# A change to a kernel

A Trainium2 kernel in Tile. Each change is traced through the code before it is run; then its result is given, and at the end why.

## The inputs

The reference program's inputs, by name, type and shape:

~~~text
x: float32 [2, 2048, 512]
ctx_1024: float32 [2, 77, 512]
L0_attn_W_in: float32 [1552, 512]
L0_attn_conv_w: float32 [1536, 4]
L0_attn_conv_b: float32 [1536]
L0_attn_A_param: float32 [16]
L0_attn_dt_bias: float32 [16]
L0_attn_W_out: float32 [512, 512]
L0_xattn_q_w: float32 [512, 512]
L0_xattn_q_b: float32 [512]
L0_xattn_k_w: float32 [512, 512]
L0_xattn_k_b: float32 [512]
L0_xattn_v_w: float32 [512, 512]
L0_xattn_v_b: float32 [512]
L0_xattn_o_w: float32 [512, 512]
L0_xattn_o_b: float32 [512]
L0_ffn_slot_query: float32 [1, 16, 512]
L0_ffn_d_Wq: float32 [512, 512]
L0_ffn_d_Wk: float32 [512, 512]
L0_ffn_d_Wv: float32 [512, 512]
L0_ffn_d_Wo: float32 [512, 512]
L0_ffn_d_bq: float32 [512]
L0_ffn_d_bk: float32 [512]
L0_ffn_d_bv: float32 [512]
L0_ffn_d_bo: float32 [512]
L0_ffn_c_Wq: float32 [512, 512]
L0_ffn_c_Wk: float32 [512, 512]
L0_ffn_c_Wv: float32 [512, 512]
L0_ffn_c_Wo: float32 [512, 512]
L0_ffn_c_bq: float32 [512]
L0_ffn_c_bk: float32 [512]
L0_ffn_c_bv: float32 [512]
L0_ffn_c_bo: float32 [512]
L0_ffn_e_ln_g: float32 [16, 512]
L0_ffn_e_ln_b: float32 [16, 512]
L0_ffn_e_W1: float32 [16, 512, 2048]
L0_ffn_e_b1: float32 [16, 2048]
L0_ffn_e_Wg: float32 [16, 512, 2048]
L0_ffn_e_bg: float32 [16, 2048]
L0_ffn_e_W2: float32 [16, 2048, 512]
L0_ffn_e_b2: float32 [16, 512]
~~~

## The kernel

This version passes the check below. Parts that the changes do not touch are left out, as marked.

~~~python
from contextlib import ExitStack
import numpy as np
import concourse.bass as bass
import concourse.tile as tile
from concourse import mybir
from concourse._compat import with_exitstack
FP = mybir.dt.float32
FR = mybir.dt.float32r
AF = mybir.ActivationFunctionType
ALU = mybir.AluOpType
AX = mybir.AxisListType
PSUM = bass.MemoryType.PSUM
B, T, D, H, DH = 2, 2048, 512, 16, 32
S = 77
NE, FF = 16, 2048
SCRATCH = 1024
NL = 3
EPS = 1e-5
TB = 256
NT = T // TB
RS = float(1.0 / np.sqrt(np.float32(DH)))
V_CW, V_CB, V_DTB, V_A = 0, 48, 60, 61
V_QB, V_KB, V_DQ, V_DK, V_DV, V_CQ, V_CK, V_CV, V_DO = 62, 66, 70, 74, 78, 82, 86, 90, 94
NV = 98
C_ID, C_TRI, C_BLK, C_NEG, C_PRE, C_HALF, C_SUM4, C_SEL = 0, 128, 256, 384, 464, 592, 720, 752
NC_ = C_SEL + 256
# ... lines 27 to 61 left out
def weave(flows, depth, lag):
    flows = list(flows)
    live, since = [], lag
    while flows or live:
        if flows and len(live) < depth and (since >= lag or not live):
            live.append(flows.pop(0))
            since = 0
# ... lines 69 to 74 left out
TUNED = {'plan': [['W', ['x2_transposed', 3, 1], 'V', 'G'], ['V', 'W', 'G', ['scaled', 0, 0]],
# ... lines 76 to 78 left out
          ['V', ['x1_transposed', 0, 1], ['o_proj', 2, 1], 'L', 'G', 'W', ['collect', 3]]],
 'E': {'uf': 2,
# ... lines 81 to 88 left out
       'x2': 0,
       'syl': 2,
       'g1': 0,
       'g0': 0,
       'd1': 2,
       'g2': 1,
       'xob': 2},
# ... lines 96 to 102 stand in the diff
 'fzt': 5,
 'fot': 3,
 'fp': 5,
 'fph': 2,
 'lead': 2,
 'beats': 8,
 'ord': 1,
# ... lines 110 to 162 left out
 'head': [['load', 0], ['scaled', 0, 0], ['out_proj', 0, 0], ['load', 1], ['scaled', 0, 1], ['scaled', 1, 0], ['x1_transposed', 0, 0],
# ... lines 164 to 169 left out
          ['values', 0, 1, 1], ['values', 0, 1, 2], ['values', 0, 1, 3], ['x2_transposed', 0, 0], ['gather', 1, 0, 0], ['weigh', 1, 0, 2],
          ['values', 1, 0, 0], ['out_proj', 2, 1], ['gather', 1, 0, 1], ['load', 3], ['values', 1, 0, 1], ['weigh', 1, 0, 3], ['o_proj', 0, 1],
          ['x1_transposed', 2, 1], ['gather', 1, 0, 2], ['x2_transposed', 0, 1], ['weigh', 1, 1, 0], ['values', 1, 0, 2], ['gather', 1, 0, 3],
          ['scaled', 3, 0], ['values', 1, 0, 3], ['weigh', 1, 1, 1], ['gather', 1, 1, 0], ['out_proj', 3, 0], ['weigh', 1, 1, 2], ['queries', 2, 0],
          ['gather', 1, 1, 1], ['values', 1, 1, 0], ['dispatch', 0], ['o_proj', 1, 0], ['queries', 2, 1], ['weigh', 1, 1, 3], ['gather', 1, 1, 2]],
 'drain': [['values', 12, 1, 1], ['gather', 12, 1, 3], ['values', 12, 1, 2], ['weigh', 13, 0, 0], ['scaled', 14, 1], ['x2_transposed', 12, 0],
           ['values', 12, 1, 3], ['weigh', 13, 0, 1], ['p_transposed', 11], ['gather', 13, 0, 0], ['x1_transposed', 14, 0], ['weigh', 13, 0, 2],
           ['values', 13, 0, 0], ['out_proj', 14, 1], ['gather', 13, 0, 1], ['values', 13, 0, 1], ['x1_transposed', 14, 1], ['load', 15],
           ['o_proj', 12, 1], ['gather', 13, 0, 2], ['weigh', 13, 1, 0], ['weigh', 13, 0, 3], ['weigh', 13, 1, 1], ['values', 13, 0, 2],
           ['collect', 11], ['x2_transposed', 12, 1], ['gather', 13, 0, 3], ['gather', 13, 1, 0], ['values', 13, 0, 3], ['scaled', 15, 0],
           ['out_proj', 15, 0], ['gather', 13, 1, 1], ['weigh', 13, 1, 2], ['values', 13, 1, 0], ['dispatch', 12], ['queries', 14, 0],
           ['weigh', 13, 1, 3], ['gather', 13, 1, 2], ['scaled', 15, 1], ['o_proj', 13, 0], ['queries', 14, 1], ['values', 13, 1, 1],
           ['gather', 13, 1, 3], ['values', 13, 1, 2], ['weigh', 14, 0, 0], ['x2_transposed', 13, 0], ['p_transposed', 12], ['values', 13, 1, 3],
           ['weigh', 14, 0, 1], ['gather', 14, 0, 0], ['weigh', 14, 0, 2], ['values', 14, 0, 0], ['out_proj', 15, 1], ['x1_transposed', 15, 0],
           ['gather', 14, 0, 1], ['values', 14, 0, 1], ['x1_transposed', 15, 1], ['o_proj', 13, 1], ['gather', 14, 0, 2], ['weigh', 14, 0, 3],
           ['collect', 12], ['x2_transposed', 13, 1], ['weigh', 14, 1, 0], ['gather', 14, 0, 3], ['values', 14, 0, 2], ['values', 14, 0, 3],
           ['weigh', 14, 1, 1], ['queries', 15, 0], ['gather', 14, 1, 0], ['gather', 14, 1, 1], ['weigh', 14, 1, 2], ['dispatch', 13],
# ... lines 187 to 197 stand in the diff
 'pld': '1111111111111111',
 'lse': '00000000',
 'x2': 2,
 'zt': 2,
 'qb': 2}
@with_exitstack
def tile_decoder(ctx, tc, a, out, dbg=None, upto=9, opt=None):
    nc = tc.nc
    dbg = dbg or {}
    opt = opt or TUNED
    pe, act, dve, pool = nc.tensor, nc.scalar, nc.vector, nc.gpsimd
    def mm(o, l, r, start, stop, **kw):
        return pe.matmul(o, lhsT=l, rhs=r, start=start, stop=stop, **kw)
    def cp(e, o, i):
        (act.copy, dve.tensor_copy, pool.tensor_copy)[e](o, i)
# ... lines 213 to 215 left out
    def split(hi, lo, src, lo_eng=None, hi_eng=0):
        cp(hi_eng, hi, src)
        (lo_eng or dve).tensor_tensor(lo, src, hi, ALU.subtract)
    def three(o, lh, ll, rh, rl, nk=4):
        n = 0
        for k in range(nk):
            for l, r in ((lh, rh), (lh, rl), (ll, rh)):
                mm(o, l(k), r(k), n == 0, n == 3 * nk - 1)
                n += 1
# ... lines 225 to 227 left out
    const = ctx.enter_context(tc.tile_pool(name="const", bufs=1, side="left"))
    cst = const.tile([128, NC_], FP, name="cst")
    vec = const.tile([128, NV], FP, name="vec")
    nc.scalar.dma_start(vec, a["vec"])
    ident = cst[:, C_ID:C_ID + 128]
# ... lines 233 to 238 left out
    keep = ctx.enter_context(tc.tile_pool(name="keep", bufs=1, side="left"))
    L = [keep.tile([128, 2], FP, name=f"L{b}") for b in range(B)]
    ML = [keep.tile([128, 2], FP, name=f"M{b}") for b in range(B)]
    sT = {}
    for nm in ("sqT", "egT", "ebT", "b2T"):
        sT[nm] = keep.tile([128, 4, 16], FP, name=nm + "s")
# ... lines 245 to 247 left out
    kq_, o_ = (mid.enter_context(tc.tile_pool(name=nm, bufs=1, side="right")) for nm in ("kq", "ob"))
    kqh = kq_.tile([128, 4, 256], FR, name="kqh")
    kql = kq_.tile([128, 4, 256], FR, name="kql")
    cb = kq_.tile([128, 2], FP, name="cb")
# ... lines 252 to 258 left out
    with ExitStack() as st:
        class Pools:
            def __init__(self, prefix, groups, **kw):
                self.of = {}
                for n, tags in enumerate(groups):
                    pool_ = st.enter_context(tc.tile_pool(name=f"{prefix}{n}", bufs=1, **kw))
                    self.of.update((t, pool_) for t in tags.split())
            def tile(self, shape, dt, name, tag=None, bufs=1):
                return self.of[tag or name].tile(shape, dt, tag=tag or name, bufs=bufs, name=name)
        sb = Pools("a_sb", ("xt xh xl raw t1 hi lo dec e0", "BcE CE XE", "XO", "BcO", "CO",
                            "wtok wdt one chalf offs halo ut xw ssb Bt gm BS CS sw ctxT kst vb qs"), side="right")
        ps = Pools("a_ps", ("sps", "pj", "p", "u"), space=PSUM)
        dr = st.enter_context(tc.tile_pool(name="a_dr", bufs=1, space=bass.MemoryType.DRAM))
# ... lines 272 to 363 left out
        def setup():
# ... lines 365 to 381 left out
            for b in range(B):
                for h in range(2):
# ... lines 384 to 386 left out
                    for r in range(4):
                        sr = slice(32 * r, 32 * r + 32)
# ... lines 389 to 402 left out
            for h in range(2):
# ... lines 404 to 411 left out
                for r in range(4):
                    sr = slice(32 * r, 32 * r + 32)
# ... lines 414 to 439 left out
        def project(i):
# ... lines 441 to 443 left out
            for nm in ("Bc", "C", "X"):
                cv[nm] = sb.tile([128, 4, TB], FP, tag=nm + "EO"[i % 2], bufs=1, name=nm)
            for q, nm in ((1, "Bc"), (0, "C"), (2, "X")):
                assert q == 1 or ("wi", q, 3) in ready_
                for mp in range(2):
# ... lines 449 to 452 left out
                    for j in range(2):
                        ms = slice((mp * 2 + j) * 128, (mp * 2 + j) * 128 + 128)
# ... lines 455 to 476 left out
                if q < 2:
                    scr[nm] = dr.tile([2, D, TB], FR, tag=nm, bufs=3, name="scr" + nm)
# ... lines 479 to 497 left out
        def scan_ready(c):
            i = c // 2
            cv = cvs[i][0]
            Bc, X = cv["Bc"], cv["X"]
# ... lines 502 to 589 left out
        first = first_operands()
# ... lines 591 to 594 left out
        for i in range(1, NT - 1):
            emit(SEQ.get("s%d" % i) or SEQ.get("s") or spread(("S", 16), ("P", 12), ("U", 3), ("V", 2)), "SP",
                 S=chain(scan(2 * i - 1), scan(2 * i)), P=project(i + 1), **later)
        emit(SEQ.get("l") or spread(("S", 16), ("W", 3)) + "S" * 8, "SWUV",
             S=chain(scan(2 * NT - 3), scan(2 * NT - 2), scan(2 * NT - 1)), W=next_weights(), **later)
# ... lines 600 to 604 left out
    zp_ = zst.enter_context(tc.tile_pool(name="zp", bufs=1, side="left", reuse_waits="tile"))
    Z = [zp_.tile([128, 2, D], FP, name=f"Z{b}") for b in range(B)]
    (wo_h, wo_l), (qw_h, qw_l), (ow_h, ow_l) = (state[nm] for nm in ("W_outT", "q_w", "o_w"))
    def stats(pool_, z, p=128, tg=""):
# ... lines 609 to 620 left out
    with ExitStack() as st:
        psb = {tag: st.enter_context(tc.tile_pool(name="b_" + tag, bufs=n, space=PSUM, reuse_waits="tile"))
               for tag, n in (("y", 1), ("mm", 2), ("tr", 2), ("sc", 2))}
        sbq, sb1, sb0 = (st.enter_context(tc.tile_pool(name=nm, bufs=1, side="right", reuse_waits="tile"))
                         for nm in ("b_q", "b_x1T", "b_in"))
        sbz, sbx, sb = (st.enter_context(tc.tile_pool(name=nm, bufs=1, side="right", reuse_waits="tile"))
                        for nm in ("b_zt", "b_x1", "b_sb"))
        sb2 = st.enter_context(tc.tile_pool(name="b_sb2", bufs=1, side="right", reuse_waits="tile"))
        def PT(tag, shape=(128, 512), bufs=2):
            return psb[tag].tile(list(shape), FP, tag=tag, bufs=bufs, name=tag)
        def hi_lo(tag, shape, bufs=1):
            pl = {"yy": sb0, "x1T": sb1, "q": sbq}[tag] if tag in ("yy", "x1T", "q") else sb2 if tag in ("x2", "x2T", "dt") else sb
            return (pl.tile(shape, FR, tag=tag + "h", bufs=bufs, name=tag + "h"),
                    pl.tile(shape, FR, tag=tag + "l", bufs=bufs, name=tag + "l"))
        def transposed(src, th, tl, s):
            tp = PT("tr")
            for k in range(4):
                pe.transpose(tp[:, k * 128:k * 128 + 128], src[:, k * 128:k * 128 + 128], ident)
            tv = tp.rearrange("p (k t) -> p k t", t=128)
# ... lines 640 to 645 stand in the diff
            for s in range(2):
                t0 = i * TB + s * 128
                g = t0 // 512
                xt = sb0.tile([128, D], FP, tag="xt", bufs=opt.get("xt", 3), name="xt")
                nc.sync.dma_start(xt, a["x"][b, t0:t0 + 128, :])
                ut = sb0.tile([128, 4, 128], FP, tag="ut", bufs=opt.get("utb", 2), name="ut")
                nc.sync.dma_start(ut, Ud[i][:, :, s * 128:s * 128 + 128])
# ... lines 653 to 656 left out
                ts[n]["ld", s] = (xt, ut, fb)
        def scaled(n, s):
            xt, ut, fb = ts[n]["ld", s]
            (act, dve, pool)[EN.get('uf', 1)].tensor_tensor(ut, ut, fb, ALU.mult)
            yh, yl = hi_lo("yy", [128, 4, 128], opt.get("yyb", 2))
            split(yh, yl, ut, (act, dve, pool)[EN.get('syl', 2)], EN.get('syh', 0))
            ts[n]["yy", s] = (yh, yl)
        def out_proj(n, s):
            xt = ts[n].pop(("ld", s))[0]
            yh, yl = ts[n].pop(("yy", s))
# ... lines 667 to 687 left out
        def queries(n, mp):
# ... lines 689 to 691 left out
            for q in range(2):
                m = mp * 2 + q
                ms = slice(m * 128, m * 128 + 128)
# ... lines 695 to 700 left out
        def weigh(n, s, hg):
            b, i = divmod(n, NT)
            ss = slice(s * 128, s * 128 + 128)
            if hg == 0:
                ts[n]["mx", s] = (sb.tile([128, 16], FP, tag="mx", bufs=2, name="mx"),
# ... lines 706 to 712 left out
            sv = sc[:, 0:4 * S].rearrange("p (r s) -> p r s", s=S)
            if i == 0 and s == 0:
                sm = sb.tile([128, 4, S], FP, tag="pp", bufs=opt.get("pp", 5), name="sm")
                dve.tensor_tensor(sm, sv, cst[:, C_NEG:C_NEG + S].unsqueeze(1).to_broadcast([128, 4, S]), ALU.add)
                sv = sm
# ... lines 718 to 729 left out
            (act, dve, pool)[EN.get('d%d' % hg, 2)].tensor_tensor(pp, pp, den[:, h4].unsqueeze(2).to_broadcast([128, 4, S]), ALU.mult)
            ts[n]["pp", s, hg] = pp
        def gather(n, s, hg):
            pp = ts[n].pop(("pp", s, hg))
            pt = sb.tile([S, 4, 128], FP, tag="pt", bufs=opt.get("pt", 3), name="pt")
            tp = PT("tr")
            for r in range(4):
                pe.transpose(tp[0:S, r * 128:r * 128 + 128], pp[:, r, :], ident)
            cp(EN.get('g%d' % hg, 1 - hg % 2), pt, tp[0:S, :].rearrange("p (r t) -> p r t", t=128))
            ts[n]["pt", s, hg] = pt
        def values(n, s, hg):
            b = n // NT
            if hg == 0:
                ts[n]["y", s] = PT("y", bufs=1)
            yp = ts[n]["y", s]
            pt = ts[n].pop(("pt", s, hg))
            for r in range(4):
# ... lines 747 to 761 stand in the diff
            x2 = sb2.tile([128, D], FP, tag="x2", bufs=opt.get("x2b", 2), name="x2")
            if EN.get('x2', 0) == 0:
                act.activation(x2, zt, AF.Identity, bias=rs[:, 1:2], scale=rs[:, 0:1])
            else:
                (act, dve, pool)[EN.get('x2', 0)].tensor_scalar(x2, zt, rs[:, 0:1], rs[:, 1:2], ALU.mult, ALU.add)
# ... lines 767 to 832 stand in the diff
                    if it == "L":
                        op_ = ("load", p + 1)
                    elif isinstance(it, str):
                        k = 8 * p + q8 - {"W": 0, "V": LV, "G": LG}[it]
                        n, s = (k // 8 - 2, 1) if k % 8 < 4 else (k // 8 - 1, 0)
                        op_ = ({"W": "weigh", "V": "values", "G": "gather"}[it], n, s, k % 4)
                    else:
                        op_ = (it[0], p - it[1], *it[2:])
                    if 0 <= op_[1] < N:
                        yield op_
        ops = [("load", 0)]
        for p in range(N + 5):
            ops.extend(period(p))
        done = set()
        def needs(f, n, *a_):
# ... lines 848 to 858 left out
            if f == "gather":
                return [x("weigh", *a_)]
            if f == "values":
                return [x("gather", *a_)] + [x("values", a_[0], k) for k in range(a_[1])]
            if f == "o_proj":
                return [x("values", a_[0], 3), x("x1_transposed", *a_)]
            if f == "x2_transposed":
                return [x("o_proj", *a_)] + [x("x2_transposed", 0)] * a_[0]
            if f == "dispatch":
                return [x("x2_transposed", 0), x("x2_transposed", 1)] + ([("dispatch", n - 1)] if n % NT else [])
            if f == "p_transposed":
                return [x("dispatch")]
            if f == "collect":
                return [x("p_transposed")] + ([("collect", n - 1)] if n % NT else [])
            return []
        H, R = opt.get("nh", 60), opt.get("nr", 110)
        if opt.get("head"):
# ... lines 876 to 891 stand in the diff
                nc.sync.dma_start(dbg["L"][b], L[b])
    mid.close()
    if upto <= 2:
        return
    slot = ctx.enter_context(tc.tile_pool(name="slot", bufs=1, side="right", reuse_waits="tile"))
    hT = slot.tile([128, 4, 32], FP, name="hT")
    bb = slot.tile([128, 512 + opt.get("pad", 72)], FP, name="bb")[:, 0:512]
    nc.scalar.dma_start(bb, a["bb"])
    oT = slot.tile([128, 4, 32], FP, name="oT")
    slabs = {c: ctx.enter_context(tc.tile_pool(name="ew" + c, bufs=1, side="right", reuse_waits="tile")) for c in "012"}
    est = ctx.enter_context(ExitStack())
    esb = est.enter_context(tc.tile_pool(name="e_sb", bufs=1, side="right", reuse_waits="tile"))
    cst_ = ExitStack()
# ... lines 905 to 919 stand in the diff
                if tag == "mm":
                    tag, bufs = f"mm{turn_[0]}", 1
                    turn_[0] ^= 1
                return psb[tag].tile(shape, dt, tag=tag, bufs=bufs, name=name)
        count, last = [0], {}
        first = opt.get("first", "AB674501892GH3JIFEDC")
        held = {}
        order, kept = first, {12 * (NE - NL): "0", 12 * NE + 1: "1", 12 * NE + 2: "2"}
        while len(order) < 12 * NE + 3:
            n, free = len(order), "6745018923"
# ... lines 930 to 932 left out
            order += kept.get(n) or min(free, key=order.rfind)
        def slab(c, shape):
            return slabs[c].tile(shape, FP, tag="ew" + c, bufs=1, name="ew" + c)
        def weights(src, shape=[128, HW]):
            t = slab(order[count[0]], shape)
            count[0] += 1
            last["dma"] = nc.sync.dma_start(t, src)
            return t
        def load(e, names=("e_W1", "e_Wg", "e_W2"), most=99):
            for nm in names:
                v = a[nm][e] if nm == "e_W2" else a[nm][e].rearrange("(p k) f -> p (k f)", k=4)
                for k in range(4):
                    h = held.setdefault(e, {})
                    if (nm, k) not in h and most > 0:
# ... lines 947 to 988 stand in the diff
            return v.rearrange("p (b s) -> p b s", s=16).unsqueeze(1).to_broadcast([128, 4, B, 16])
        dve.tensor_tensor(o1T, op, over_slots(sT["sqT"]), ALU.add)
        def mean(v):
            part = sb.tile([128, 32], FP, tag="part", bufs=2, name="part")
            dve.tensor_reduce(part, v.rearrange("p j b s -> p (b s) j"), AX.X, ALU.add)
            mp = ps.tile([128, 32], FP, tag="mm", bufs=2, name="mp")
            mm(mp, mean_w, part, True, True)
# ... lines 996 to 999 left out
        dve.tensor_tensor(hc, o1T, over_features(mv), ALU.subtract)
# ... lines 1001 to 1005 left out
        act.activation(rs, vp, AF.Ln, bias=epsc)
        act.activation(rs, rs, AF.Exp, scale=-0.5)
# ... lines 1008 to 1018 left out
    if upto <= 3:
        cst_.close()
        return
    Qc = []
    if True:
        qst = ExitStack()
        yac = ps.tile([128, 512], FP, tag="y", bufs=1, name="yac")
        tail = {}
        def beat(e, at):
            if e >= NE - NL:
                n = tail["n"] = tail.get("n", -1) + 1
                b0, b1 = opt.get("b0", 0), opt.get("b1", 22)
                k = [max(0, min(1, (i - b0) / (b1 - b0))) * 3 * NT for i in (n, n + 1)]
                with tc.issue_after(at.ins):
                    for _ in range(int(k[1]) - int(k[0])):
# ... lines 1034 to 1040 stand in the diff
                    for i in range(4):
                        at = mm(up[32 * i:32 * i + 32, :], hT[:, k, :],
                                wt[nm, k][:, i * 512:i * 512 + 512], k == 0, k == 3)
                    if k == 0:
                        for i in range(4):
# ... lines 1046 to 1057 stand in the diff
            aT = esb.tile([128, 4, 4, 32], FP, tag="aT", bufs=3, name="aT")
            pool.memset(aT, 0.0)
            for b in range(B):
                dve.tensor_copy(aT[:, :, :, 16 * b + e], tp[:, :, :, 16 * b + e])
            yield
            for i in range(4):
                for c in range(4):
# ... lines 1065 to 1068 left out
        def to_features(src, th, tl, s, tp):
            for k in range(4):
                pe.transpose(tp[:, k * 128:k * 128 + 128], src[:, k * 128:k * 128 + 128], ident)
            split(th[:, :, s * 128:s * 128 + 128], tl[:, :, s * 128:s * 128 + 128], tp.rearrange("p (k t) -> p k t", t=128))
        def query_room():
            qcp = ctx.enter_context(tc.tile_pool(name="qcp", bufs=1, side="left", reuse_waits="tile"))
            Qc.extend(qcp.tile([128, 4, T], FP, name=f"Qc{b}") for b in range(B))
            for nm in ("c_Wk", "c_Wv"):
                bd[nm] = qcp.tile([128, 4, B, 4, 16], FP, name=nm + "d")
                pool.memset(bd[nm], 0.0)
            qsb = qst.enter_context(tc.tile_pool(name="q_sb", bufs=1, side="left", reuse_waits="tile"))
# ... lines 1080 to 1082 left out
                wr = qsb.tile([128, D], FP, tag="x2", bufs=2, name="wr")
# ... lines 1084 to 1086 left out
        def queries(room, units, PS):
            qsb, cqh, cql = room
            for u in units:
# ... lines 1090 to 1092 left out
                for s in range(2):
                    x2 = qsb.tile([128, D], FP, tag="x2", bufs=2, name="x2")
# ... lines 1095 to 1097 left out
                for mp in range(2):
                    qq = PS("mm", (128, 2, TB))
                    for q in range(2):
                        ms = slice((mp * 2 + q) * 128, (mp * 2 + q) * 128 + 128)
# ... lines 1102 to 1108 left out
        def experts():
            for e in range(NE):
# ... lines 1111 to 1114 left out
                elif e == NE - 1:
                    load(e)
                    for_ = last["dma"].ins
                    with tc.issue_after(for_):
                        cw["c_Wv"] = weights(a["c_Wv"].rearrange("(p k) m -> p k m", k=4), [128, 4, D])
                    with tc.issue_after(last["dma"].ins):
                        cw["c_Wo"] = weights(rows_of("c_Wo"), [128, 4, D])
                yield from expert(e)
        cw, bd = {}, {}
        eg_ = experts()
        for _ in range(8):
            next(eg_)
        dve.tensor_tensor(oT.rearrange("p k (b s) -> p k b s", s=16), o1T,
                          sT["b2T"].unsqueeze(2).to_broadcast([128, 4, B, 16]), ALU.add)
        cst_.close()
        zst.close()
# ... lines 1131 to 1149 stand in the diff
            for m in range(4):
                mm(tp[:, m, :], kr[m // 2][:, m % 2 * 128:m % 2 * 128 + 128], cst[:, C_SUM4:C_SUM4 + 32], True, True)
            return tp.rearrange("p m (b s) -> p m b s", s=16)
        def by_heads(dst, src, cv, n):
            for r in range(4):
                sr = slice(32 * r, 32 * r + 32)
                dve.tensor_tensor(dst(sr, r), src(sr), vec[sr, cv:cv + 4].unsqueeze(2).unsqueeze(3).to_broadcast([32, 4, B, n]), ALU.add)
        side_ = queries(room, range(B * NT), PE_)
        NS_ = 4 * (NE - NL - 2)
        for n in range(NS_):
            next(eg_)
            for _ in range((n + 1) * 6 * B * NT // (NS_ - opt.get("qe", 2)) - n * 6 * B * NT // (NS_ - opt.get("qe", 2))):
                next(side_, None)
        for _ in side_:
            pass
        qst.close()
# ... lines 1166 to 1174 stand in the diff
            return n // NT, n % NT * TB
        def early():
            for g in range(B * NT // 2):
                b, t0 = where(2 * g)
                mx_.append(epp.tile([128, 4, 16], FP, name=f"mx{g}"))
                sum_.append(epp.tile([128, 4, 16], FP, name=f"sm{g}"))
                es = [esp.tile([128, 512], FP, tag=f"es{m}", bufs=1, name="es") for m in range(2)]
                for m in range(2):
                    lp = PE_("mm", (128, 512))
                    for q in range(2):
                        mm(lp[64 * q:64 * q + 64, :], bd["c_Wk"][:, 2 * m + q, b].rearrange("p r s -> p (r s)"),
# ... lines 1186 to 1188 left out
                for h in range(2):
                    sc = PE_("tr", (128, 2, 16, 16))
# ... lines 1191 to 1217 left out
    with ExitStack() as st:
        sb = st.enter_context(tc.tile_pool(name="f_sb", bufs=1, side="right", reuse_waits="tile"))
        psf = {tag: st.enter_context(tc.tile_pool(name="f_" + tag, bufs=n, space=PSUM, reuse_waits="tile"))
               for tag, n in (("o", opt.get("fo", 4)), ("sc", 2), ("tr", 2))}
        def PT(tag, shape):
            tag = "o" if tag == "mm" else tag
            return psf[tag].tile(list(shape), FP, tag=tag, bufs={"o": opt.get("fo", 4)}.get(tag, 2), name="f" + tag)
# ... lines 1225 to 1248 left out
        def last_slots(g):
# ... lines 1250 to 1253 left out
            ls = sb.tile([128, 512], FP, tag="ls", bufs=2, name="ls")
            cp(int(opt.get("lse", "01010101")[g]), ls, lp)
            live["l", g] = ls
        def factors(g):
            ls = live.pop(("l", g))
# ... lines 1259 to 1294 left out
        def turn(n):
            xr, p = live[n]
            tp = PT("tr", (128, 2, 2, 128))
# ... lines 1298 to 1310 left out
        def finish(n):
# ... lines 1312 to 1328 left out
            e.tensor_scalar(sq, sq, -0.5 / D, -0.5 * EPS, ALU.mult, ALU.add)
            e.tensor_tensor(t, sq, r, ALU.mult)
            e.tensor_tensor(t, t, r, ALU.mult)
            if e is pool:
# ... lines 1333 to 1337 left out
            for s in range(2):
                e = int(opt.get("ote", "2" * 32)[2 * n + s])
                if e == 0:
                    act.activation(ot[:, s, :], zt[:, s, :], AF.Identity, bias=mean[:, s:s + 1], scale=r[:, s:s + 1])
                else:
                    engs[e].tensor_scalar(ot[:, s, :], zt[:, s, :], r[:, s:s + 1], mean[:, s:s + 1], ALU.mult, ALU.add)
                if n == B * NT - 1:
# ... lines 1345 to 1355 stand in the diff
                slot_outputs(b, m)
        def split_of(b):
            for m in range(2):
                split_outputs(b, m)
        if opt.get("vaf", 1):
            by_heads(lambda sr, r: bd["c_Wv"][sr, :, :, r, :], lambda sr: vt_[sr], V_CV, 16)
            after(("lt", 0), values_of, 0)
# ... lines 1363 to 1369 left out
        for n in range(B * NT + 2):
# ... lines 1371 to 1420 left out
~~~

## The check

Each version is built for the chip and then run in the instruction-level simulator with its race detector on. The run must end, and the outputs must be finite and agree with the reference within bounds. A version can fail by a data race, a semaphore race, a deadlock, NaN or inf, wrong values, a read of memory that it has not written, or a refusal by the build. The simulator fills memory that was never written with NaN and refuses most reads of bytes that still belong to an earlier tile. Tile gives a tile its slot at its first write; tiles of one tag take their slots in the order in which the code first writes them, while other ready work may be reordered; a deadlock over slots is found when the kernel is built.

## Change 1, to the kernel above

~~~diff
--- before.py
+++ after.py
@@ -96,7 +96,7 @@
  'lg': 1,
  'lv': 2,
  'dv': [1, 3],
- 'first': 'ABCD067451892GH3JIFEKLM',
+ 'first': 'ABCD06745981I3JK2GHFELM',
  'defer': 1,
  'ppb': 1,
  'xr': 3,
@@ -187,11 +187,15 @@
            ['values', 14, 1, 0], ['weigh', 14, 1, 3], ['o_proj', 14, 0], ['queries', 15, 1], ['gather', 14, 1, 2], ['values', 14, 1, 1],
            ['gather', 14, 1, 3], ['values', 14, 1, 2], ['x2_transposed', 14, 0], ['values', 14, 1, 3], ['weigh', 15, 0, 0], ['p_transposed', 13],
            ['weigh', 15, 0, 1], ['o_proj', 14, 1], ['gather', 15, 0, 0], ['weigh', 15, 0, 2], ['values', 15, 0, 0], ['gather', 15, 0, 1],
-           ['weigh', 15, 0, 3], ['gather', 15, 0, 2], ['x2_transposed', 14, 1], ['values', 15, 0, 1], ['collect', 13], ['weigh', 15, 1, 0],
-           ['weigh', 15, 1, 1], ['values', 15, 0, 2], ['weigh', 15, 1, 2], ['gather', 15, 0, 3], ['values', 15, 0, 3], ['gather', 15, 1, 0],
-           ['gather', 15, 1, 1], ['dispatch', 14], ['values', 15, 1, 0], ['weigh', 15, 1, 3], ['o_proj', 15, 0], ['gather', 15, 1, 2],
-           ['values', 15, 1, 1], ['gather', 15, 1, 3], ['x2_transposed', 15, 0], ['values', 15, 1, 2], ['values', 15, 1, 3], ['p_transposed', 14],
-           ['o_proj', 15, 1], ['collect', 14], ['x2_transposed', 15, 1], ['dispatch', 15], ['p_transposed', 15], ['collect', 15]],
+           ['weigh', 15, 0, 3], ['gather', 15, 0, 2], ['x2_transposed', 14, 1], ['values', 15, 0, 1], ['collect', 13]],
+ 'last': [['weigh', 15, 1, 0], ['weigh', 15, 1, 1], ['values', 15, 0, 2], ['weigh', 15, 1, 2], ['gather', 15, 0, 3], ['weigh', 15, 1, 3],
+          ['gather', 15, 1, 0], ['slot_scores', 14, 0], ['halves', 14, 1], ['values', 15, 0, 3], ['gather', 15, 1, 1], ['slot_scores', 14, 1],
+          ['values', 15, 1, 0], ['gather', 15, 1, 2], ['values', 15, 1, 1], ['o_part', 15, 0, 0], ['o_part', 15, 0, 1],
+          ['gather', 15, 1, 3], ['o_part', 15, 0, 2], ['values', 15, 1, 2], ['o_part', 15, 0, 3], ['values', 15, 1, 3],
+          ['slot_weights', 14, 0], ['slot_weights', 14, 1], ['o_part', 15, 1, 0], ['o_part', 15, 1, 1], ['o_part', 15, 1, 2],
+          ['o_part', 15, 1, 3], ['slot_sums', 14, 0], ['slot_sums', 14, 1], ['x2_transposed', 15, 0],
+          ['x2_transposed', 15, 1], ['slot_scores', 15, 0], ['slot_scores', 15, 1], ['slot_weights', 15, 0], ['halves', 15, 0],
+          ['halves', 15, 1], ['slot_sums', 15, 0], ['slot_weights', 15, 1], ['slot_sums', 15, 1]],
  'pme': 0,
  'b1': 27,
  'vb1': 5,
@@ -640,6 +644,8 @@
             act.copy(th[:, :, s * 128:s * 128 + 128], tv)
             dve.tensor_tensor(tl[:, :, s * 128:s * 128 + 128], tv, th[:, :, s * 128:s * 128 + 128], ALU.subtract)
         N = B * NT
+        at_ = [None]
+        LATE = ((N - 2, 1), (N - 1, 0), (N - 1, 1))
         ts = [dict() for _ in range(N)]
         def load(n):
             b, i = divmod(n, NT)
@@ -747,15 +753,25 @@
                 h = hg * 4 + r
                 mm(yp[32 * r:32 * r + 32, hg * 128:hg * 128 + 128], vt[b][:, 32 * h:32 * h + 32], pt[:, r, :], True, True)
             if hg == 3:
-                yh, yl = hi_lo("yv", [128, 4, 128], 1)
-                split(yh, yl, ts[n].pop(("y", s)).rearrange("p (k t) -> p k t", t=128))
-                ts[n]["yv", s] = (yh, yl)
+                yh, yl = ts[n]["yv", s] = hi_lo("yv", [128, 4, 128], 1)
+                yv = ts[n].pop(("y", s)).rearrange("p (k t) -> p k t", t=128)
+                w = 2 if (n, s) == (N - 1, 1) else 4
+                for k in range(0, 4, w):
+                    split(yh[:, k:k + w], yl[:, k:k + w], yv[:, k:k + w])
         def o_proj(n, s):
+            for k in range(4):
+                o_part(n, s, k)
+        def o_part(n, s, k):
             b, i = divmod(n, NT)
             t0 = i * TB + s * 128
-            yh, yl = ts[n].pop(("yv", s))
-            op = PT("mm")
-            three(op, lambda k: yh[:, k, :], lambda k: yl[:, k, :], lambda k: ow_h[:, k, :], lambda k: ow_l[:, k, :])
+            yh, yl = ts[n]["yv", s]
+            if k == 0:
+                ts[n]["op"] = PT("mm")
+            op = ts[n]["op"]
+            for m, (l, r) in enumerate(((yh, ow_h), (yh, ow_l), (yl, ow_h))):
+                at_[0] = mm(op, l[:, k, :], r[:, k, :], k == 0 and m == 0, k == 3 and m == 2)
+            if k < 3:
+                return
             zt = sbz.tile([128, D], FP, tag="zt", bufs=opt.get("zt", 3), name="zt")
             dve.tensor_tensor(zt, op, ts[n].pop(("x1", s)), ALU.add)
             rs = stats(sbz, zt)
@@ -767,66 +783,92 @@
             (nc.scalar if opt.get("xs",1)==1 else nc.gpsimd).dma_start(x2d[b, t0:t0 + 128, :], x2)
             if "x2" in dbg:
                 nc.sync.dma_start(dbg["x2"][b, t0:t0 + 128, :], x2)
+            ts[n]["x2", s] = (x2,)
+            if (n, s) not in LATE:
+                halves(n, s)
+        def halves(n, s):
+            x2 = ts[n]["x2", s][-1]
             x2h, x2l = hi_lo("x2", [128, D], opt.get("x2", 4))
             split(x2h, x2l, x2, (act, dve, pool)[EN.get('sxl', 2)], EN.get('sxh', 0))
             ts[n]["x2", s] = (x2h, x2l, x2)
         def x2_transposed(n, s):
             if s == 0:
                 ts[n]["x2T"] = hi_lo("x2T", [128, 4, TB], 1)
-            x2h, x2l, x2 = ts[n]["x2", s]
-            transposed(x2, *ts[n]["x2T"], s)
-            ts[n]["x2", s] = (x2h, x2l)
+            x2 = ts[n]["x2", s][-1]
+            if (n, s) == (N - 1, 1):
+                th, tl = ts[n]["x2T"]
+                for k2 in (slice(0, 2), slice(2, 4)):
+                    tp = PT("tr")
+                    for k in range(k2.start, k2.stop):
+                        at_[0] = pe.transpose(tp[:, k % 2 * 128:k % 2 * 128 + 128], x2[:, k * 128:k * 128 + 128], ident)
+                    split(th[:, k2, 128:], tl[:, k2, 128:], tp[:, 0:256].rearrange("p (k t) -> p k t", t=128))
+            else:
+                transposed(x2, *ts[n]["x2T"], s)
+        def slot_scores(n, m):
+            b, i = divmod(n, NT)
+            x2Th, x2Tl = ts[n]["x2T"]
+            if m == 0 or whole(n):
+                ts[n]["dm"] = [sb2.tile([128, 2], FP, tag=nm, bufs=2, name=nm) for nm in ("dm", "nb", "al", "ls")]
+                ts[n]["pd"] = sb2.tile([128, 2, TB], FP, tag="pd", bufs=1, name="pd")
+            dp = PT("mm")
+            both = (0, 1) if whole(n) else (m,)
+            for k, m_ in enumerate(both):
+                ms = slice(m_ * 128, m_ * 128 + 128)
+                three(dp[:, k * TB:k * TB + TB], lambda k: kqh[:, k, ms], lambda k: kql[:, k, ms],
+                      lambda k: x2Th[:, k, :], lambda k: x2Tl[:, k, :])
+            h = slice(both[0], both[-1] + 1)
+            dm, nb, al, ls = (t[:, h] for t in ts[n]["dm"])
+            M_, L_, cb_ = ML[b][:, h], L[b][:, h], cb[:, h]
+            dve.tensor_reduce(dm, dp[:, 0:len(both) * TB].rearrange("p (m t) -> p m t", t=TB), AX.X, ALU.max)
+            dve.tensor_tensor(dm, dm, cb_, ALU.add)
+            if i > 0:
+                dve.tensor_tensor(dm, dm, M_, ALU.max)
+                dve.tensor_tensor(al, M_, dm, ALU.subtract)
+                act.activation(al, al, AF.Exp)
+            dve.tensor_copy(M_, dm)
+            dve.tensor_tensor(nb, cb_, dm, ALU.subtract)
+            pd = ts[n]["pd"]
+            for k, m_ in enumerate(both):
+                act.activation(pd[:, m_, :], dp[:, k * TB:k * TB + TB], AF.Exp, bias=nb[:, k:k + 1], accum_out=ls[:, k:k + 1])
+            if i > 0:
+                dve.tensor_tensor(L_, L_, al, ALU.mult)
+                dve.tensor_tensor(L_, L_, ls, ALU.add)
+            else:
+                dve.tensor_copy(L_, ls)
+        def whole(n):
+            return n < N - 2
         def dispatch(n):
-            b, i = divmod(n, NT)
-            x2Th, x2Tl = ts[n].pop("x2T")
-            dp = PT("mm")
-            for m in range(2):
-                ms = slice(m * 128, m * 128 + 128)
-                three(dp[:, m * TB:m * TB + TB], lambda k: kqh[:, k, ms], lambda k: kql[:, k, ms],
-                      lambda k: x2Th[:, k, :], lambda k: x2Tl[:, k, :])
-            dm, nb, al, ls = (sb2.tile([128, 2], FP, tag=nm, bufs=2, name=nm) for nm in ("dm", "nb", "al", "ls"))
-            dve.tensor_reduce(dm, dp.rearrange("p (m t) -> p m t", t=TB), AX.X, ALU.max)
-            dve.tensor_tensor(dm, dm, cb, ALU.add)
-            if i > 0:
-                dve.tensor_tensor(dm, dm, ML[b], ALU.max)
-                dve.tensor_tensor(al, ML[b], dm, ALU.subtract)
-                act.activation(al, al, AF.Exp)
-            dve.tensor_copy(ML[b], dm)
-            dve.tensor_tensor(nb, cb, dm, ALU.subtract)
-            pd = sb2.tile([128, 2, TB], FP, tag="pd", bufs=1, name="pd")
-            for m in range(2):
-                act.activation(pd[:, m, :], dp[:, m * TB:m * TB + TB], AF.Exp, bias=nb[:, m:m + 1], accum_out=ls[:, m:m + 1])
-            if i > 0:
-                dve.tensor_tensor(L[b], L[b], al, ALU.mult)
-                dve.tensor_tensor(L[b], L[b], ls, ALU.add)
-            else:
-                dve.tensor_copy(L[b], ls)
-            ts[n]["pd"] = (pd, al)
-        def p_transposed(n):
-            pd, al = ts[n].pop("pd")
-            pth, ptl = hi_lo("dt", [128, 2, 256])
+            slot_scores(n, 0)
+        def slot_weights(n, m):
+            if m == 0:
+                ts[n]["pt"] = hi_lo("dt", [128, 2, 256])
+            both = (0, 1) if whole(n) else (m,)
+            w = 128 * len(both)
             tp = PT("tr")
             for s in range(2):
-                for m in range(2):
-                    pe.transpose(tp[:, s * 256 + m * 128:s * 256 + m * 128 + 128], pd[:, m, s * 128:s * 128 + 128], ident)
-            split(pth, ptl, tp.rearrange("p (s m) -> p s m", m=256))
-            ts[n]["pd"] = (pth, ptl, al)
+                for k, m_ in enumerate(both):
+                    at_[0] = pe.transpose(tp[:, s * w + k * 128:s * w + k * 128 + 128], ts[n]["pd"][:, m_, s * 128:s * 128 + 128], ident)
+            split(*(t[:, :, both[0] * 128:both[0] * 128 + w] for t in ts[n]["pt"]), tp[:, 0:2 * w].rearrange("p (s m) -> p s m", s=2))
+        def p_transposed(n):
+            slot_weights(n, 0)
+        def slot_sums(n, m):
+            b, i = divmod(n, NT)
+            pth, ptl = ts[n]["pt"]
+            x2 = [ts[n]["x2", s] for s in range(2)]
+            ms = slice(m * 128, m * 128 + 128)
+            zp = PT("mm")
+            three(zp, lambda s: pth[:, s, ms], lambda s: ptl[:, s, ms], lambda s: x2[s][0], lambda s: x2[s][1], 2)
+            if i > 0:
+                dve.scalar_tensor_tensor(Z[b][:, m, :], Z[b][:, m, :], ts[n]["dm"][2][:, m:m + 1], zp, ALU.mult, ALU.add)
+            else:
+                dve.tensor_copy(Z[b][:, m, :], zp)
         def collect(n):
-            b, i = divmod(n, NT)
-            pth, ptl, al = ts[n].pop("pd")
-            x2 = [ts[n].pop(("x2", s)) for s in range(2)]
             for m in range(2):
-                ms = slice(m * 128, m * 128 + 128)
-                zp = PT("mm")
-                three(zp, lambda s: pth[:, s, ms], lambda s: ptl[:, s, ms], lambda s: x2[s][0], lambda s: x2[s][1], 2)
-                if i > 0:
-                    dve.scalar_tensor_tensor(Z[b][:, m, :], Z[b][:, m, :], al[:, m:m + 1], zp, ALU.mult, ALU.add)
-                else:
-                    dve.tensor_copy(Z[b][:, m, :], zp)
+                slot_sums(n, m)
         PLAN = opt.get("plan") or DEFPLAN
         LV, LG = opt.get("lv", 2), opt.get("lg", 1)
         fns = {f.__name__: f for f in (load, scaled, x2_transposed, queries, dispatch, o_proj, p_transposed, out_proj, x1_transposed,
-                                       collect, weigh, values, gather)}
+                                       collect, weigh, values, gather, o_part, halves, slot_scores, slot_weights, slot_sums)}
         def period(p):
             for q8, items in enumerate(PLAN):
                 for it in items:
@@ -876,16 +918,30 @@
             hd = [tuple(o) for o in opt["head"]]
             assert sorted(hd) == sorted(ops[:len(hd)])
             ops[:len(hd)] = hd
-        if opt.get("drain"):
-            dr_ = [tuple(o) for o in opt["drain"]]
-            assert sorted(dr_) == sorted(ops[-len(dr_):])
-            ops[-len(dr_):] = dr_
+        last_ = [tuple(o) for o in opt["last"]]
+        PARTS = {"slot_scores": ("dispatch",), "slot_weights": ("p_transposed",), "slot_sums": ("collect",), "o_part": ("o_proj",)}
+        begun = {(PARTS[o[0]][0], o[1], *o[2:-1]) for o in last_ if o[0] in PARTS}
+        dr_ = [tuple(o) for o in opt["drain"]]
+        rest = dr_ + [o for o in last_ if o[0] not in PARTS and o[0] != "halves"] + sorted(begun)
+        assert sorted(rest) == sorted(ops[-len(rest):])
+        ops[-len(rest):] = dr_
         for o in ops:
             assert all(d in done for d in needs(*o)), o
             assert o not in done
             done.add(o)
             fns[o[0]](*o[1:])
-        assert len(done) == N * (1 + 2 + 2 + 2 + 2 + 24 + 2 + 2 + 3)
+        traced = nc.cur_bb.bb.instructions
+        marks = {}
+        before = next(i for i in reversed(traced) if i.engine == mybir.EngineType.PE)
+        for o in last_:
+            since = len(traced)
+            fns[o[0]](*o[1:])
+            for i_ in traced[since:]:
+                if i_.engine == mybir.EngineType.PE:
+                    tc.add_manual_dep(i_, before.name, mybir.DependencyInfo(mybir.DependencyClass.NoSync, mybir.DependencyReason.DATA),
+                                      reason="order")
+                    before = i_
+            marks[o] = before
         if "Z" in dbg:
             for b in range(B):
                 nc.sync.dma_start(dbg["Z"][b], Z[b])
@@ -905,15 +961,17 @@
     HW = 2048
     for c in "3456789":
         slabs[c] = est.enter_context(tc.tile_pool(name="ew" + c, bufs=1, side="right", reuse_waits="tile"))
-    for c in "ABCDEFGHIJKLM":
+    for c in "ABCDEFGHIJK":
         slabs[c] = cst_.enter_context(tc.tile_pool(name="ew" + c, bufs=1, side="left", reuse_waits="tile"))
     sb = cst_.enter_context(tc.tile_pool(name="c_sb", bufs=1, side="left", reuse_waits="tile"))
+    for c in "LM":
+        slabs[c] = cst_.enter_context(tc.tile_pool(name="ew" + c, bufs=1, side="left", reuse_waits="tile"))
     o1T = sb.tile([128, 4, B, 16], FP, name="o1T")
     if True:
         psb = {tag: est.enter_context(tc.tile_pool(name="d_" + tag, bufs=n, space=PSUM, reuse_waits="tile"))
                for tag, n in (("mm0", 1), ("ug", 2), ("y", 1), ("w", 1), ("tr", 2), ("mm1", 1))}
         psb["w"].tile([128, 512], FP, tag="w", bufs=1, name="wps")
-        turn_ = [0]
+        turn_ = [1]
         class ps:
             @staticmethod
             def tile(shape, dt, tag, bufs, name):
@@ -947,42 +1005,49 @@
                         most -= 1
                         h[nm, k] = weights(v[:, k * HW:(k + 1) * HW])
         load(0, ("e_W1", "e_Wg"), opt.get("nfirst", 6))
-        dwv, dwo = (slab(c, [128, 4, D]) for c in opt.get("dwc", "KL"))
+        dwv, dwo = (slab(c, [128, 4, D]) for c in opt.get("dwc", "LM"))
         nc.sync.dma_start(dwv, rows_of("d_Wv"))
         nc.sync.dma_start(dwo, rows_of("d_Wo"))
         load(0, ("e_W1", "e_Wg"), 8 - opt.get("nfirst", 6))
         dve.tensor_tensor(sT["sqT"], sT["sqT"], vec[:, V_DO:V_DO + 4].unsqueeze(2).to_broadcast([128, 4, 16]), ALU.add)
         mean_w = sb.tile([128, 128], FP, name="mean_w")
         pool.memset(mean_w, 1.0 / D)
-        zT = slab(opt.get("ztc", "M"), [128, 4, B, 2, 128])
-        for b in range(B):
+        zT = {}
+        def sums(b):
             lr = sb.tile([128, 2], FP, tag="lr", bufs=2, name="lr")
-            dve.reciprocal(lr, L[b])
             for m in range(2):
+                dve.reciprocal(lr[:, m:m + 1], L[b][:, m:m + 1])
                 dg = sb.tile([128, 128], FP, tag="dg", bufs=4, name="dg")
                 dve.tensor_scalar(dg, ident, lr[:, m:m + 1], None, ALU.mult)
                 tp = ps.tile([128, 4, 128], FP, tag="tr", bufs=2, name="tp")
                 for k in range(4):
                     mm(tp[:, k, :], Z[b][:, m, k * 128:k * 128 + 128], dg, True, True)
-                (act.copy if m else dve.tensor_copy)(zT[:, :, b, m, :], tp)
+                if b == 0:
+                    zT[m] = esb.tile([128, 4, B, 128], FP, tag="sa", bufs=2, name="zT")
+                (act.copy if m else dve.tensor_copy)(zT[m][:, :, b, :], tp)
+        with tc.issue_after(marks["slot_sums", B * NT - 2, 1]):
+            sums(0)
         aoT = sb.tile([128, 4, B, 16], FP, name="aoT")
-        aop = ps.tile([128, 4, B, 64], FP, tag="mm", bufs=2, name="aop")
-        for hg in range(4):
-            for k in range(4):
-                mm(aop[:, hg], dwv[:, k, hg * 128:hg * 128 + 128], zT[:, k, :, hg // 2, 64 * (hg % 2):64 * (hg % 2) + 64], k == 0, k == 3)
-        for r in range(4):
-            sr = slice(32 * r, 32 * r + 32)
-            dve.tensor_tensor(aoT[sr], aop[sr, :, :, 16 * r:16 * r + 16],
-                              vec[sr, V_DV:V_DV + 4].unsqueeze(2).unsqueeze(3).to_broadcast([32, 4, B, 16]), ALU.add)
-        og = ps.tile([128, 512], FP, tag="mm", bufs=2, name="og")
-        for hg in range(4):
-            mm(og[32 * hg:32 * hg + 32, :], aoT[:, hg].rearrange("p b s -> p (b s)"), dwo[:, hg, :], True, True)
-        oc = [sb.tile([128, 2, 128], FP, name=f"oc{i}") for i in range(2)]
+        sums(1)
+        for q in range(2):
+            aop = ps.tile([128, 2, B, 64], FP, tag=("mm", "w")[q], bufs=(2, 1)[q], name="aop")
+            for h in range(2):
+                hg = 2 * q + h
+                for k in range(4):
+                    mm(aop[:, h], dwv[:, k, hg * 128:hg * 128 + 128], zT[q][:, k, :, 64 * h:64 * h + 64], k == 0, k == 3)
+            for r in range(4):
+                sr = slice(32 * r, 32 * r + 32)
+                dve.tensor_tensor(aoT[sr, 2 * q:2 * q + 2], aop[sr, :, :, 16 * r:16 * r + 16],
+                                  vec[sr, V_DV + 2 * q:V_DV + 2 * q + 2].unsqueeze(2).unsqueeze(3).to_broadcast([32, 2, B, 16]), ALU.add)
+        oc = sb.tile([128, 4, 128], FP, name="oc")
         for i, eng in ((0, dve.tensor_copy), (1, act.copy)):
-            eng(oc[i], og.rearrange("p (f j) -> p j f", j=4)[:, 2 * i:2 * i + 2, :])
-        op = ps.tile([128, 4, B, 16], FP, tag="mm", bufs=2, name="op")
+            og = ps.tile([128, 256], FP, tag="mm", bufs=2, name="og")
+            for hg in range(4):
+                mm(og[32 * hg:32 * hg + 32, :], aoT[:, hg].rearrange("p b s -> p (b s)"), dwo[:, hg, i * 256:i * 256 + 256], True, True)
+            eng(oc[:, :, i * 64:i * 64 + 64], og.rearrange("p (f j) -> p j f", j=4))
+        op = ps.tile([128, 4, B, 16], FP, tag="ug", bufs=2, name="op")
         for j in range(4):
-            mm(op[:, j], oc[j // 2][:, j % 2, :], cst[:, C_SUM4:C_SUM4 + 32], True, True)
+            mm(op[:, j], oc[:, j, :], cst[:, C_SUM4:C_SUM4 + 32], True, True)
         def over_slots(v):
             return v.unsqueeze(2).to_broadcast([128, 4, B, 16])
         def over_features(v):
@@ -1034,7 +1099,7 @@
                         next(tail["early"], None)
         def expert(e):
             wt = held.pop(e)
-            act2 = []
+            sv = esb.tile([128, 2, 512], FP, tag="sa", bufs=2, name="sv")
             for j, nm in enumerate(("e_W1", "e_Wg")):
                 up = ps.tile([128, 512], FP, tag="ug", bufs=2, name="up")
                 for k in range(4):
@@ -1046,12 +1111,10 @@
                             mm(up[32 * i:32 * i + 32, :], cst[:, C_SEL + (j * 4 + i) * 32:C_SEL + (j * 4 + i) * 32 + 32], bb,
                                False, False)
                     beat(e, at)
-                sv = esb.tile([128, 512], FP, tag="sv", bufs=2, name="sv")
-                last["silu"] = act.activation(sv, up, AF.Silu)
-                act2.append(sv)
+                last["silu"] = act.activation(sv[:, j], up, AF.Silu)
                 yield
-            ag = esb.tile([128, 512], FP, tag="ag", bufs=2, name="ag")
-            dve.tensor_tensor(ag, act2[0], act2[1], ALU.mult)
+            ag = sv[:, 0]
+            dve.tensor_tensor(ag, ag, sv[:, 1], ALU.mult)
             tp = ps.tile([128, 4, 4, 32], FP, tag="tr", bufs=2, name="tp")
             for c in range(4):
                 pe.transpose(tp[:, c].rearrange("p i r -> p (i r)"), ag[:, c * 128:c * 128 + 128], ident)
@@ -1131,19 +1194,22 @@
         room = query_room()
         def PE_(tag, shape):
             return ps.tile(list(shape), FP, tag=tag, bufs=2, name=tag)
-        def slots_now(on):
-            ysb = [esb.tile([128, 2, 128], FP, tag="sv", bufs=2, name="ysb") for i in range(2)]
+        def slots_now(on=None):
+            both = esb.tile([128, 2, 512], FP, tag="sa", bufs=2, name="ysb")
+            ysb = [both[:, 0, i * 256:i * 256 + 256].rearrange("p (j f) -> p j f", f=128) for i in range(2)]
             for i, eng in ((0, dve.tensor_copy), (1, act.copy)):
                 eng(ysb[i], yac.rearrange("p (f j) -> p j f", j=4)[:, 2 * i:2 * i + 2, :])
             yp = ps.tile([128, 4, 32], FP, tag="mm", bufs=2, name="yp")
             for k in range(4):
                 mm(yp[:, k, :], ysb[k // 2][:, k % 2, :], cst[:, C_SUM4:C_SUM4 + 32], True, True)
+            if on is None:
+                on = both[:, 0, 0:128].rearrange("p (k r) -> p k r", r=32)
             dve.tensor_tensor(on, yp, oT, ALU.add)
-        def slot_heads(nm, on, PS, pool_, tags=("kr0", "kr1")):
+            return on, [both[:, 1, i * 256:i * 256 + 256] for i in range(2)]
+        def slot_heads(nm, on, PS, kr):
             kp = PS("mm", (128, 512))
             for k in range(4):
                 mm(kp[32 * k:32 * k + 32, :], on[:, k, :], cw[nm][:, k, :], True, True)
-            kr = [pool_.tile([128, 256], FP, tag=t, bufs=2, name="kr") for t in tags]
             dve.tensor_copy(kr[0], kp[:, 0:256])
             act.copy(kr[1], kp[:, 256:512])
             tp = PS("tr", (128, 4, 32))
@@ -1166,9 +1232,8 @@
         epp = ctx.enter_context(tc.tile_pool(name="e_p", bufs=1, side="left", reuse_waits="tile"))
         esp = ctx.enter_context(tc.tile_pool(name="es", bufs=1, side="left", reuse_waits="tile"))
         xrp = ctx.enter_context(tc.tile_pool(name="xrp", bufs=1, side="left", reuse_waits="tile"))
-        on = esb.tile([128, 4, 32], FP, tag="ag", bufs=2, name="on")
-        slots_now(on)
-        kt = slot_heads("c_Wk", on, PE_, esb, ("sv", "sv"))
+        on, kr = slots_now()
+        kt = slot_heads("c_Wk", on, PE_, kr)
         by_heads(lambda sr, r: bd["c_Wk"][sr, :, :, r, :], lambda sr: kt[sr], V_CK, 16)
         prob, mx_, sum_ = [], [], []
         def where(n):
@@ -1345,11 +1410,13 @@
                     nc.sync.dma_start(out[b, t0 + s * 128:t0 + s * 128 + 128, :], ot[:, s, :])
             if n < B * NT - 1:
                 nc.sync.dma_start(out[b, t0:t0 + TB, :].rearrange("(s p) m -> p s m", p=128), ot)
-        kt = slot_heads("c_Wk", oT, PT, sb)
+        def rows_room():
+            return [sb.tile([128, 256], FP, tag=t, bufs=2, name="kr") for t in ("kr0", "kr1")]
+        kt = slot_heads("c_Wk", oT, PT, rows_room())
         by_heads(lambda sr, r: bdl[sr, :, :, NL * r:NL * r + NL], lambda sr: kt[sr, :, :, NE - NL:], V_CK, NL)
         lead = opt.get("lead", 2)
         last_slots(0)
-        vt_ = slot_heads("c_Wv", oT, PT, sb)
+        vt_ = slot_heads("c_Wv", oT, PT, rows_room())
         factors(0)
         def values_of(b):
             for m in range(2):
~~~

### Trace

1. Hunks in order.
 - `first`: slab order string. `drain` loses its tail, `last` is new.
 - `at_`, `LATE`. `values` splits y into `yv` (w=2 for (15,1)). `o_proj` becomes four `o_part`.
 - `halves` takes over x2h/x2l. `x2_transposed(15,1)` runs in two "tr" halves. `dispatch`, `p_transposed` and `collect` become `slot_scores`, `slot_weights` and `slot_sums`.
 - Runner: new asserts, a NoSync PE chain, `marks`.
 - Pools L, M are opened after `c_sb`; `turn_` starts at 1; `dwc` default is "LM".
 - `zT` goes to `esb` tag "sa". `aop` is split over "mm" and "w", `og` in halves, `oc` is one tile, `op` goes to "ug".
 - Expert: one `sv` [128,2,512] in "sa", with `ag` in place. `slots_now`/`slot_heads` carve one "sa" tile; `rows_room` is for the f phase.

2. `first`. Old string: 23 letters. New: A B C D 0 6 7 4 5 9 8 1 | I 3 J K 2 G H F E L M = 12 + 11 = 23, with no repeats, ten digits and A to M. Expert 0 takes indices 0 to 11; expert 1 takes 12 to 22 plus index 23. Index 23 comes from `min(free, key=order.rfind)`, filtered by lines left out; `kept` is keyed by position and is unchanged. L and M hold `dwv`/`dwo` first and weights at 21 and 22. Could index 21 wait for ever? `dwv` is released by the `aop` matmuls, which need only zT and `dwv`, not later loads. Closed. The `nfirst` loads A B C D 0 6 or similar never touch L or M before the two DMAs. An override of `dwc` or `nfirst` in the left-out options cannot be excluded.

3. Asserts on `rest`. The removed drain tail has 25 ops. `last` without parts and halves: weigh 4 (15,1,0..3), gather 15,0,3 and 15,1,0..3 (5), values 15,0,2, 15,0,3 and 15,1,0..3 (6), x2_transposed 2 = 17. `begun`: from `o[2:-1]`, ("dispatch",14), ("dispatch",15), the same for p_transposed and collect, and ("o_proj",15,0), ("o_proj",15,1) = 8. 17+8 = 25. The multiset matches; `ops` is then cut to `dr_`. The remaining drain ops keep their order, so `needs` holds as before. Closed.

4. `last` order, producer before reader by hand.
 - gather(15,0,3) follows its weigh in drain's replacement head: weigh(15,0,3) stands in drain.
 - values(15,0,2) reads pt from gather(15,0,2), in drain.
 - values(15,0,3) writes yv(15,0); o_part(15,0,k) follows.
 - values(15,1,3) writes yv(15,1), bufs=1, after o_part(15,0,3).
 - slot_scores(14,0) reads x2T(14), whose halves were written by x2_transposed(14,0) and (14,1) in drain.
 - halves(14,1) precedes slot_sums(14,0); halves(15,0) and (15,1) precede slot_sums(15,0).
 All closed.

5. Single-buffer rings under the forced PE order.
 - x2T: x2_transposed(15,0) comes after slot_scores(14,1).
 - pd: slot_scores(15,0) comes after slot_weights(14,1).
 - dt: slot_weights(15,0) comes after slot_sums(14,1).
 - y: values(15,1,0) waits for the yv(15,0) split, which waits for o_proj(14,1) in drain.
 - "mm" with 2: dp(14,0), dp(14,1), op(15,0), op(15,1), zp... each is fully read before the slot's next owner's matmuls in the trace. No dp or zp is opened between o_part(15,0,0) and (15,0,3).
 - pt live: at most 2. pp live: at most 4, as in the old order.
 The chain edges all point backward in trace order, so a cycle needs a slot whose old reader is traced after the new write.

6. Is there such a slot in x2? 'x2': 2 gives x2h/x2l two buffers. halves(14,0) in drain needs x2h(13,0), read by collect(13), traced after o_proj(14,0). collect(13) does not read x2h(14,0), and x2_transposed(14,0) reads `x2` only, so PE goes on. halves(14,1) needs x2h(13,1): collect(13). halves(15,0) and (15,1) need slot_sums(14,*): earlier in trace. Plain x2 (`x2b` default 2): x2(15,1) needs x2(14,1), whose readers are x2_transposed(14,1), halves(14,1) and the store, all earlier. No cycle. `x2b` may be set in a left-out line; even with 1, the reads of x2(15,0) need nothing from x2(15,1).

7. `slot_scores` arithmetic. For n<14, both=(0,1): h=0:2, dp 512 columns, as in the old dispatch. For n=14, m=1: h=1:2, dp columns 0:256, dm[:,1:2], bias nb[:,0:1] of the sliced view = column 1, `pd[:,1,:]`. al is formed before `dve.tensor_copy(M_, dm)`. The tiles are created at m==0 and kept in `ts`. At i==0 (n=0, 8), al is unwritten and unread, because `slot_sums` copies. The lambda parameter k shadows the outer k harmlessly. Closed.

8. `slot_weights`: w=128 puts s=1 at columns 128:256, and `tp[:, 0:256]` as (s=2, m=128) goes to `pt[:, :, m*128:+128]`. With w=256 the old layout returns. `slot_sums` reads `ms` of that and `ts[n]["dm"][2]` = al. al has two buffers: al(15) waits for al(13), used in drain. Closed.

9. `o_part`: the same 12 matmuls in the same order, start at k=0,m=0, stop at k=3,m=2. `values` and `gather` between them write other banks, so `first_mm` of those does not touch op's bits: the Trainium skill's PSUM page has it clear only the bank of its own output. x2_transposed(15,1): transposes at columns 0 and 128, split to `th[:, k2, 128:]`, shapes [128,2,128]. Closed.

10. Chain and marks. `before` starts at the last PE instruction traced; edges are same-engine NoSync, the documented form. TensorE matmuls start and complete in program order by the same PSUM page, so no wait is lost; data waits remain Tile's. Whether `traced` is a live list is unseen; if it were a copy, no edges would be added and marks would stay valid instructions. Key ("slot_sums",14,1) exists.

11. `sums(0)` after that mark. It needs Z[0] and L[0], finished at n=7. tp sits in d_tr (banks 5,6, over b_sc, whose last use is weigh 15,1,3). zT may lie over live b-phase bytes; `reuse_waits="tile"` makes the copies wait, and nothing in `last` reads anything from sums. Could the stalled tp tiles block PE? sums(1) is traced later than every op in `last`, and `last` uses no d_ tile. Closed.

12. zT shape [128,4,B,128] = 4096 B, `sv` [128,2,512] = 4096 B, two buffers = 8192 B. Before: sv 2×2048 + ag 2×2048 = 8192 B. Equal. oc: 2048 B against 2×1024 B. M stays 8192 B. Moving L and M past c_sb leaves the left total equal, and stack closing order holds, all in `cst_`.

13. Front chain. hg=2q+h reads zT[q] columns 64h, the same as the old hg//2, hg%2. aop is 256 fp32, one bank. q=1 goes to "w", where `wps` was made but never written, so it has no slot to release. og: 256 columns to f=64, j=4, into `oc[:, :, 64i:64i+64]`, the old channel 4f+j. op in "ug" is first written before any `up`, and hT depends on it. mm turns: aop mm1, og mm0, og mm1, next mm0, each with one buffer and readers traced before reuse. Each start flag opens a group after the previous one closed in its quadrant.

14. "sa" ring: zT0, zT1, sv(0)... sv(0) waits for zT0, read by aop q=0, upstream of hT. `dve.tensor_tensor(ag, ag, sv[:,1])` is exact in-place elementwise. `slots_now`: ysb fills both[:,0]; `on` overwrites columns 0:128 after yp's matmuls, since the add reads yp; kr lies in both[:,1], disjoint. After 8+44 nexts the generator would stand at an expert boundary. Other callers of `slots_now` are unseen, but the signature still accepts `on`. `rows_room` makes the old kr0/kr1 tiles.

15. Weighing: no fault found. The riskiest new access is the forced PE order over one-buffer tiles (pd, dt, x2T, yv), closed by the positions of slot_weights(14,1), slot_sums(14,1), slot_scores(14,1) and o_part(15,0,3) in `last`. Next comes zT written early over b-phase bytes, closed by `reuse_waits="tile"`. The residue lies in left-out options. The forecast is a pass.

Verdict before the run: it passes the check (chance of passing: 82 in 100).

### Result

The version passed the check. It also gave the right result on a Trainium2 chip.

## Why change 1 passed

A near version deadlocked:

~~~text
DeadlockException: Deadlock detected!
Tile ew0_12406 (needed by I-12407, InstDMACopy from kernel.py::997) is waiting for a slot of tag 'ew0' (without tag= or offset=, a tile's tag is its name) of pool 'ew0' (bufs=1); all of that tag's slots are held by ew0_12251.
Tile ew6_12597 (needed by I-12598, InstDMACopy from kernel.py::997) is waiting for a slot of tag 'ew6' (without tag= or offset=, a tile's tag is its name) of pool 'ew6' (bufs=1); all of that tag's slots are held by ew6_12253.
[cut]
~~~

From that version to this one:

~~~diff
--- before.py
+++ after.py
@@ -190,9 +190,9 @@
            ['weigh', 15, 0, 3], ['gather', 15, 0, 2], ['x2_transposed', 14, 1], ['values', 15, 0, 1], ['collect', 13]],
  'last': [['weigh', 15, 1, 0], ['weigh', 15, 1, 1], ['values', 15, 0, 2], ['weigh', 15, 1, 2], ['gather', 15, 0, 3], ['weigh', 15, 1, 3],
-          ['gather', 15, 1, 0], ['slot_scores', 14, 0], ['values', 15, 0, 3], ['gather', 15, 1, 1], ['slot_scores', 14, 1],
+          ['gather', 15, 1, 0], ['slot_scores', 14, 0], ['halves', 14, 1], ['values', 15, 0, 3], ['gather', 15, 1, 1], ['slot_scores', 14, 1],
           ['values', 15, 1, 0], ['gather', 15, 1, 2], ['values', 15, 1, 1], ['o_part', 15, 0, 0], ['o_part', 15, 0, 1],
           ['gather', 15, 1, 3], ['o_part', 15, 0, 2], ['values', 15, 1, 2], ['o_part', 15, 0, 3], ['values', 15, 1, 3],
           ['slot_weights', 14, 0], ['slot_weights', 14, 1], ['o_part', 15, 1, 0], ['o_part', 15, 1, 1], ['o_part', 15, 1, 2],
-          ['o_part', 15, 1, 3], ['halves', 14, 1], ['slot_sums', 14, 0], ['slot_sums', 14, 1], ['x2_transposed', 15, 0],
+          ['o_part', 15, 1, 3], ['slot_sums', 14, 0], ['slot_sums', 14, 1], ['x2_transposed', 15, 0],
           ['x2_transposed', 15, 1], ['slot_scores', 15, 0], ['slot_scores', 15, 1], ['slot_weights', 15, 0], ['halves', 15, 0],
           ['halves', 15, 1], ['slot_sums', 15, 0], ['slot_weights', 15, 1], ['slot_sums', 15, 1]],
@@ -753,10 +753,10 @@
                 h = hg * 4 + r
                 mm(yp[32 * r:32 * r + 32, hg * 128:hg * 128 + 128], vt[b][:, 32 * h:32 * h + 32], pt[:, r, :], True, True)
-            parts = 2 if (n, s) == (N - 1, 1) else 1
-            if hg % 2 == 1 and (parts == 2 or hg == 3):
-                if hg < 2 or parts == 1:
-                    ts[n]["yv", s] = hi_lo("yv", [128, 4, 128], 1)
-                k2 = slice(hg - 1 if parts == 2 else 0, hg + 1)
-                split(*(t[:, k2] for t in ts[n]["yv", s]), ts[n]["y", s].rearrange("p (k t) -> p k t", t=128)[:, k2])
+            if hg == 3:
+                yh, yl = ts[n]["yv", s] = hi_lo("yv", [128, 4, 128], 1)
+                yv = ts[n].pop(("y", s)).rearrange("p (k t) -> p k t", t=128)
+                w = 2 if (n, s) == (N - 1, 1) else 4
+                for k in range(0, 4, w):
+                    split(yh[:, k:k + w], yl[:, k:k + w], yv[:, k:k + w])
         def o_proj(n, s):
             for k in range(4):
~~~

The closest call is the one-buffer `yv` ring under the forced PE order. `values(15,1,3)` is the first writer of `yv(15,1)`, and in `last` it follows `['o_part', 15, 0, 3]`, the final reader of `yv(15,0)`. The line `if hg == 3:` keeps both the new tile and its split there.

The near version made the tile and split its first half at `hg` 1. `['values', 15, 1, 1]` stands before `['o_part', 15, 0, 0]`. That split waits for the slot, so for `o_part(15,0,3)`. The NoSync chain puts those matmuls behind `values(15,1,2)`, which writes the same `y` PSUM tile that the split reads. Tile's rule that same-bank accesses of two engines within a tensor are serialized makes `values(15,1,2)` wait for the split. The cycle closes.

The printed message names only `ew0_12406` and `ew6_12597`, weight slabs held by `ew0_12251` and `ew6_12253`. These are likely downstream: expert matmuls that never run never release their slabs. It does not name `yv`, and it is cut.

The near version also ran `halves(14,1)` after `o_part(15,1,3)`. With the default two buffers of plain `x2`, that made it a reader of `x2(14,1)` traced after the first write of `x2(15,1)`, which takes that slot. Its split is not a PE instruction, so the chain does not hold it, and the slots it takes are freed by `collect(13)`, so no cycle follows from the printed lines. Neither edit was run alone.

The trace in hindsight. Step 5 decided it, with its rule that a cycle needs a slot whose old reader is traced after the new write; step 15 names `yv` and `o_part(15,0,3)`. Step 5 did not spell out that the wait would pass through the shared `y` bank. Recounted: 17 + 8 = 25 ops, 23 slab characters, 8192 bytes for "sa" before and after, and 44 values of `n`.

Doubts now settled in effect: the left-out options, the slab ring and the expert boundary cause no failure. Step 2 rested on unseen overrides and the left-out filter, step 10 on whether `traced` is live, step 13 on "w" being unwritten elsewhere, and step 14 on left-out yields and callers.

To carry over. When a forced PE order interleaves two units sharing a one-buffer tile, check that the new tile's first write is traced after the old tile's last reader, and follow waits through a PSUM tile that is split before later matmuls fill the rest of it.
